# Group-normalised attention combined with a modulated deformable convolution over four images

A Trainium2 kernel in raw Bass, and a series of changes to it. Each change is traced through the code, then its result is given.

The kernel walks four images of eight 512-position steps each. `prepare` normalises an image and builds its keys and values, and each step then runs attention, the offset convolution and the sampling of earlier tiles. PE fills a two-slot PSUM `ring`; readers on ACT and DVE release a slot through `ring_free`, and `ring_full` counts the fills. Pool gathers eight of the nine taps by indirect DMA, with small "rest" additions into `carrier` between the gathers, while the ninth tap is computed densely from `fx` by `columns_of_group` on PE and `dense_group` on DVE. SP issues the loads of constants, images, steps and `fx` and the stores of `out` from `feat_old`, and explicit semaphores order dependent work between engines and inside DVE.

## The inputs

The reference program's inputs, by name, type and shape:

~~~text
x: float32 [4, 128, 64, 64]
L0_conv_norm_w: float32 [128]
L0_conv_norm_b: float32 [128]
L0_conv_qkv_w: float32 [384, 128]
L0_conv_qkv_b: float32 [384]
L0_conv_proj_w: float32 [128, 128]
L0_conv_proj_b: float32 [128]
L1_conv_feat_s: float32 [4, 128, 64, 64]
L1_conv_W_off: float32 [128, 256, 1, 1]
L1_conv_W_om: float32 [216, 128, 3, 3]
L1_conv_b_om: float32 [216]
L1_conv_W_dcn: float32 [128, 128, 3, 3]
L1_conv_b_dcn: float32 [128]
~~~

## The kernel

This version passes the check below. Parts that the changes do not touch are left out, as marked.

~~~python
import numpy as np
import concourse.bass as bass
from concourse import mybir
from contextlib import ExitStack
B, C, HEIGHT, WIDTH = 4, 128, 64, 64
N = HEIGHT * WIDTH
HEADS = 4
HD = C // HEADS
GN_GROUP = 4
GROUPS, TAPS = 8, 9
GC = C // GROUPS
SAMPLES = GROUPS * TAPS
QB = 512
SUB = QB // 128
STEPS_B = N // QB
STEPS = B * STEPS_B
KT = N // 128
PADW = WIDTH + 2
TABLE_TILES = -(-((HEIGHT + 1) * PADW) // 128)
TABLE_ROWS = TABLE_TILES * 128
FEAT_ROWS = TABLE_ROWS + PADW + 2
CORNERS = (0, 1, PADW, PADW + 1)
PATCH = len(CORNERS) * GC
OMC = 3 * SAMPLES
EPS = 1e-5
SCALE = float(HD) ** -0.5
ROUND = 12582912.0
USE_GN = 2
USE_K = N // 1024
USE_V = KT // 8
USES_KV = USE_GN + USE_K + USE_V
USE_Q = 1
USE_MAX = SUB * HEADS * (N // 1024)
USE_M = 2
USE_S = KT * 2
DENSE = 1
PICKED = TAPS - DENSE
PARTS = 4
CUTS = tuple(min(2 * part, PICKED) for part in range(PARTS + 1))
LAST_TAPS = CUTS[PARTS] - CUTS[PARTS - 1] + DENSE
USE_D = DENSE * (2 + GROUPS)
KT_TILE = KT // SUB
USES_PLAIN = USE_Q + USE_MAX + USE_M + USE_S + 1
USES_ATT = USES_PLAIN + SUB * USE_D
HALF = HEIGHT // 2
PART_ROWS = ((0, 1, 0, 1), (2, 0))
QPART_ROWS = ((0, 0, 1, 1), (0, 2))
USES_OM = SUB // 2
RUN, RESTS = 2, 3
STEP_COLS = SUB + 1
assert USES_KV % 2 == 0 and USES_PLAIN % 2 == 0 and USE_D % 2 == 0 and USES_OM % 2 == 0
assert KT_TILE == GROUPS and DENSE <= 2
DVE_KV, DVE_ATT, DVE_OM, DVE_POINTS, DVE_SAMPLE = 14, 9, 2, 11, 2
EXP_PARTS = (1, 4, 7, 10, 13, 16, 19, 22, 25, 28, 31)
def build(nc, x, fs, fpad, wq, wk, wv, wproj, woff, wom, wdcn, cols, bv, bom, ident, grp,
          base, steps, g8, out):
    f32, bf16, i32 = mybir.dt.float32, mybir.dt.bfloat16, mybir.dt.int32
    ACT, ALU, AX = mybir.ActivationFunctionType, mybir.AluOpType, mybir.AxisListType
    patches = [nc.dram_tensor(f"patches{b}", (TABLE_ROWS * GROUPS, PATCH), f32, kind="Internal").ap() for b in range(B)]
    k_parts = nc.dram_tensor("k_parts", (3, C, N), bf16, kind="Internal").ap()
    q_parts = nc.dram_tensor("q_parts", (3, C, QB), bf16, kind="Internal").ap()
    with ExitStack() as ctx:
        def sb(name, shape, dt=f32):
            return ctx.enter_context(nc.sbuf_tensor(name, shape, dt))
        def ps(name, shape):
            return ctx.enter_context(nc.psum_tensor(name, shape, f32))
        def sem(name):
            return ctx.enter_context(nc.semaphore(name))
# ... lines 69 to 103 left out
        ROW_A, ROW_B = 0, 4
# ... lines 105 to 107 left out
        lu = sb("lu", [128, SUB, 2, SAMPLES, 2])
        idx = sb("idx", [128, SUB, SAMPLES], i32)
        g = sb("g", [128, PARTS, 2 * GROUPS, PATCH])
        val = sb("val", [128, 2 * C])
        vt = sb("vt", [128, LAST_TAPS, 128])
        rl = sb("rl", [128, 128])
        carrier = sb("carrier", [128, 2 + PICKED * GROUPS // RUN * RESTS])
        fx = sb("fx", [128, HALF, C])
        dpos = sb("dpos", [128, SUB, 2, DENSE * GROUPS])
        hats = sb("hats", [128, DENSE * GROUPS * (128 + HEIGHT)])
        hx = hats[:, 0:DENSE * GROUPS * 128]
        hy = hats[:, DENSE * GROUPS * 128:]
        dval = sb("dval", [128, 2, DENSE * C])
        minus_x = sb("minus_x", [128, 1])
        plus_x = base_s[:, SAMPLES + 4 * GROUPS:SAMPLES + 4 * GROUPS + 1]
        ring = [ps(f"ring{i}", [128, 2, 512]) for i in range(2)]
        ps_o, ps_l = ps("ps_o", [128, 512]), ps("ps_l", [128, 512])
        ps_x = [ps(f"ps_x{i}", [128, 512]) for i in range(2)]
        turned, aligned = ps_x[0], ps_x[1][:, 0:128]
        consts_loaded, act_setup, dve_setup = sem("consts_loaded"), sem("act_setup"), sem("dve_setup")
        x_loaded, patch_copied, patch_stored = sem("x_loaded"), sem("patch_copied"), sem("patch_stored")
        patch_loaded = [sem("patch_loaded0"), sem("patch_loaded1")]
        gn_stats, std_ready, xn_ready = sem("gn_stats"), sem("std_ready"), sem("xn_ready")
        k_high, k_spilled, k_loaded = sem("k_high"), sem("k_spilled"), sem("k_loaded")
        q_spilled, q_loaded, projected, feat_ready = sem("q_spilled"), sem("q_loaded"), sem("projected"), sem("feat_ready")
# ... lines 133 to 143 left out
        dve_sample, dve_feats, dve_dense = sem("dve_sample"), sem("dve_feats"), sem("dve_dense")
        carrier_set, carried, rested = sem("carrier_set"), sem("carried"), sem("rested")
        block = ctx.enter_context(nc.Block())
        const_loads = [(wq_s, wq), (wk_s, wk), (wv_s, wv), (wproj_s, wproj),
                       (woff_s, woff), (wom_s, wom), (wdcn_s, wdcn), (cols_s, cols), (bv_s, bv), (bom_s, bom),
                       (ident_s, ident), (grp_s, grp), (base_s, base), (steps_s, steps), (g8_s, g8)]
        Q_LOADS = len(QPART_ROWS[0]) + len(QPART_ROWS[1])
        K_LOADS = USE_K * (len(PART_ROWS[0]) + len(PART_ROWS[1]))
        CONSTS = 16 * len(const_loads)
        def positive(value):
            return not isinstance(value, int) or value > 0
        def before_kv(b, k):
            return b * (USES_KV // 2 + STEPS_B * (USES_OM // 2)) + halves_before(b * STEPS_B) + k // 2
        def dense_tiles(s):
            if not isinstance(s, int):
                return (0, 1, 2, 3)
            return tuple(t for t in range(SUB) if s > 0 and 0 <= tile_number(s - 1, t) < STEPS * SUB)
        def halves_before(s):
            if not isinstance(s, int) or 2 <= s <= STEPS:
                return s * (USES_ATT // 2) - 5 * USE_D // 2
            if s > STEPS:
                return halves_before(STEPS) + len(dense_tiles(STEPS)) * USE_D // 2
            return s * (USES_PLAIN // 2)
        def uses_in(s):
            plain = 0 if isinstance(s, int) and s >= STEPS else USES_PLAIN
            return plain + len(dense_tiles(s)) * USE_D
        def before_att(s, b, k):
            oms = STEPS if isinstance(s, int) and s > STEPS else s
            return halves_before(s) + oms * (USES_OM // 2) + b * (USES_KV // 2) + USES_KV // 2 + k // 2
        def before_om(s, b, k):
            return halves_before(s) + uses_in(s) // 2 + b * (USES_KV // 2) + USES_KV // 2 + s * (USES_OM // 2) + k // 2
# ... lines 175 to 182 left out
        def score_use(s, kt, pair):
            t, j = divmod(kt, KT_TILE)
            dense = t in dense_tiles(s)
            return first_use(s, kt) + (2 * DENSE if dense and j == 0 else 0) + (2 * pair if dense else pair)
        def dense_use(s, t, j, d):
            spread = (0, 1) if isinstance(s, int) and s >= STEPS else (1, 2)
            return first_use(s, t * KT_TILE + j) + (2 * DENSE if j == 0 else 0) + spread[0] + spread[1] * d
# ... lines 190 to 197 left out
        def tile_number(s, t):
            return s * SUB + (t - 1)
        def uses_of(s, t):
            return s if t == 0 else s + 1
        def wait_slot_free(eng, before, k):
            if positive(before):
                eng.wait_ge(ring_free[k % 2], before)
        def wait_slot_read(eng, before, k):
            eng.wait_ge(ring_free[k % 2], before + 1)
        def wait_slot_full(eng, before, k):
            eng.wait_ge(ring_full, before * 2 + (k % 2 + 1))
        class InOrder:
            def __init__(self, eng, semaphore, first):
                self.eng, self.sem, self.first, self.n = eng, semaphore, first, 0
            def __call__(self, instruction):
                instruction.then_inc(self.sem, 1)
                self.n += 1
                self.eng.wait_ge(self.sem, self.first + self.n)
        def does(s):
            if not isinstance(s, int):
                return True, True, (0, 1, 2), True, True
            tiles = tuple(t for t in range(3) if 0 <= tile_number(s - 1, t) < STEPS * SUB) if s > 0 else ()
            return s < STEPS, s <= STEPS, tiles, 2 <= s, 1 <= s <= STEPS
        def om_uses(s):
            return 1 if isinstance(s, int) and s == STEPS else USES_OM
        def walk(eng, prepare, step, apart):
            prepare(0)
            for s in range(4):
                step(s, 0, s == 1)
            with eng.Fori(4, STEPS_B) as s:
                step(s, 0, False)
            with eng.Fori(1, B) as b:
                prepare(b)
                for i in range(apart):
                    step(b * STEPS_B + i, b, i == 1)
                with eng.Fori(apart, STEPS_B) as i:
                    step(b * STEPS_B + i, b, False)
            for s in range(STEPS, STEPS + 2):
                step(s, B - 1, False)
        @block.sync
        def _(sp):
            for dst, src in const_loads:
                sp.dma_start(dst[:], src).then_inc(consts_loaded, 16)
            def prepare(b):
                if positive(b):
                    sp.wait_ge(p_used, b * (STEPS_B * KT))
                sp.dma_start(xb.rearrange("p (s n) -> p s n", s=STEPS_B),
                             x[bass.ds(b * STEPS_B, STEPS_B), :, :].rearrange("s c n -> c s n")).then_inc(x_loaded, 16)
                for c in range(USE_K):
                    u, n = USE_GN + c, slice(c * 1024, (c + 1) * 1024)
                    wait_slot_read(sp, before_kv(b, u), u)
                    sp.dma_start(k_parts[:, :, n].rearrange("a c n -> c a n"), k_made).then_inc(k_spilled, 16)
                    sp.wait_ge(k_spilled, b * (16 * USE_K) + 16 * (c + 1))
                    for dst, parts in zip((k1, k2), PART_ROWS):
                        for r, part in enumerate(parts):
                            sp.dma_start(dst[r * HD:(r + 1) * HD, :, n],
                                         k_parts[part, :, n].rearrange("(h d) n -> d h n", d=HD)).then_inc(k_loaded, 16)
            def step(s, b, fresh):
                attend, _, _, late, _ = does(s)
                if attend:
                    if positive(s):
                        sp.wait_ge(dve_att, s * DVE_ATT)
                    sp.dma_start(xs[:, :], x[bass.ds(s, 1), :, :].rearrange("s c n -> c (s n)")).then_inc(tile_loaded, 16)
                    sp.dma_start(fs_s[:, :], fs[bass.ds(s, 1), :, :].rearrange("s c n -> c (s n)")).then_inc(tile_loaded, 16)
                    wait_slot_read(sp, before_att(s, b, 0), 0)
                    sp.dma_start(q_parts.rearrange("a c n -> c a n"), q_made).then_inc(q_spilled, 16)
                    sp.wait_ge(q_spilled, s * 16 + 16)
                    for dst, parts in zip((q1, q2), QPART_ROWS):
                        for r, part in enumerate(parts):
                            sp.dma_start(dst[r * HD:(r + 1) * HD, :, :],
                                         q_parts[part, :, :].rearrange("(h d) n -> d h n", d=HD)).then_inc(q_loaded, 16)
                if fresh:
                    if positive(b):
                        k = dense_use(s, 0, GROUPS - 1, DENSE - 1)
                        wait_slot_full(sp, before_att(s, b, k), k)
                    for i in range(2):
                        rows = slice((i * HALF + 1) * PADW, ((i + 1) * HALF + 1) * PADW)
                        sp.dma_start(fx[i * WIDTH:(i + 1) * WIDTH, :, :],
                                     fpad[bass.ds(b, 1), rows, :].rearrange("o (y x) c -> x (o y) c", x=PADW)[1:1 + WIDTH])\
                            .then_inc(fx_loaded, 16)
                if late:
                    sp.wait_ge(relu_used, (s - 1) * SUB)
                    sp.dma_start(out[bass.ds(s - 2, 1), :, :].rearrange("s c n -> c (s n)"), feat_old[:, :])\
                        .then_inc(out_stored, 16)
            walk(sp, prepare, step, 2)
            sp.wait_ge(out_stored, 16 * STEPS)
        @block.gpsimd
        def _(pool):
            def carry_waits(n):
                if positive(n):
                    pool.wait_ge(carried, n)
                nc.gpsimd.tensor_tensor(carrier[:, 1:2], carrier[:, 0:1], carrier[:, 0:1], ALU.add)\
                    .then_inc(carried, 1)
            nc.gpsimd.memset(carrier[:, 0:1], 0.0).then_inc(carrier_set, 1)
            pool.wait_ge(carrier_set, 1)
            def table_ready(b):
                pool.wait_ge(patch_stored, (b + 1) * (16 * TABLE_TILES))
            def gather(b, u, t):
                n = tile_number(u, t)
                for part in range(PARTS):
                    if part == 0:
                        pool.wait_ge(idx_ready[t], uses_of(u, t))
                        if positive(n):
                            pool.wait_ge(rested, n)
                    used = part_number(u, t, part) - PARTS + 1
                    if positive(used):
                        pool.wait_ge(val_ready, used)
                    carry_waits(part_number(u, t, part))
                    for j in range(CUTS[part] * GROUPS, CUTS[part + 1] * GROUPS):
                        if j % RUN == 0:
                            for r in range(1 if j == CUTS[part] * GROUPS else 0, RESTS):
                                col = 2 + j // RUN * RESTS + r
                                last = nc.gpsimd.tensor_tensor(carrier[:, col:col + 1], carrier[:, 0:1], carrier[:, 0:1],
                                                               ALU.add)
                            if j + RUN == PICKED * GROUPS:
                                last.then_inc(rested, 1)
                        nc.gpsimd.indirect_dma_start(
                            out=g[:, part, j - CUTS[part] * GROUPS, :], out_offset=None, in_=patches[b],
                            in_offset=bass.IndirectOffsetOnAxis(ap=idx[:, t, j:j + 1], axis=0),
                        ).then_inc(gathered[part], 16)
            for b in range(B):
                if b > 0:
                    gather(b - 1, b * STEPS_B, 0)
                table_ready(b)
                for t in range(1, SUB):
                    gather(b, b * STEPS_B, t)
                with pool.Fori(b * STEPS_B + 1, (b + 1) * STEPS_B) as u:
                    for t in range(SUB):
                        gather(b, u, t)
            gather(B - 1, STEPS, 0)
        @block.scalar
        def _(act):
            act.wait_ge(consts_loaded, CONSTS)
            nc.scalar.copy(ident_b[:, :], ident_s[:, :]).then_inc(act_setup, 1)
            nc.scalar.mul(woff_s[:, 1, :], woff_s[:, 1, :], 2.0).then_inc(act_setup, 1)
            def prepare(b):
                act.wait_ge(gn_stats, b * 3 + 3)
                nc.scalar.activation(std_g, var_g, ACT.Sqrt).then_inc(std_ready, 1)
                for c in range(USE_K):
                    u = USE_GN + c
                    wait_slot_full(act, before_kv(b, u), u)
                    spilled = b * (16 * USE_K) + 16 * c
                    if positive(spilled):
                        act.wait_ge(k_spilled, spilled)
                    nc.scalar.activation(k_made[:, 0, :], ring[u % 2][:, :, :].rearrange("p i n -> p (i n)"), ACT.Identity,
                                         bias=k_bias).then_inc(k_high, 1)
# ... lines 344 to 347 left out
            def make_patches(b, j):
                act.wait_ge(patch_loaded[j % 2], 64 * (b * TABLE_TILES // 2 + j // 2 + 1))
                if b * TABLE_TILES + j > 0:
                    act.wait_ge(patch_stored, 16 * (b * TABLE_TILES + j))
                nc.scalar.copy(patch_out[:, :, :, :].rearrange("p g k c -> p k g c"),
                               patch_in[:, j % 2, :, :].rearrange("p k (g c) -> p k g c", g=GROUPS)).then_inc(patch_copied, 1)
# ... lines 354 to 364 left out
            def make_hats(s, b, t):
                for d in range(DENSE):
# ... lines 367 to 370 left out
                    nc.scalar.activation(wide, ring[k % 2][:, :, :].rearrange("p i n -> p (i n)"), ACT.Abs,
                                         bias=plus_x, scale=-1.0).then_inc(ring_free[k % 2], 1)
                    k = hat_use(s, t, d, 1)
                    wait_slot_full(act, before_att(s, b, k), k)
                    nc.scalar.activation(high, ring[k % 2][:, 0, :], ACT.Abs).then_inc(ring_free[k % 2], 1)
                for axis in range(2):
                    k = hat_use(s, t, DENSE - 1, axis)
                    wait_slot_read(act, before_att(s, b, k), k)
                nc.scalar.activation(hats[:, :], hats[:, :], ACT.Relu, bias=ones_s[:, 0:1], scale=-1.0).then_inc(hats_ready, 1)
            def exps(s, b, kt):
                if kt % KT_TILE == 0 and kt // KT_TILE in dense_tiles(s):
                    make_hats(s, b, kt // KT_TILE)
                for pair in range(2):
                    u = score_use(s, kt, pair)
                    n = 2 * kt + pair
                    wait_slot_full(act, before_att(s, b, u), u)
                    used = s * KT + (kt - 1)
                    if positive(used):
                        act.wait_ge(p_used, used)
                    nc.scalar.activation(p[:, n % 4, :, :], ring[u % 2][:, :, :], ACT.Exp, scale=SCALE)\
                        .then_inc(ring_free[u % 2], 1)
                if isinstance(s, int) and s < B:
                    for j in range(kt * TABLE_TILES // KT, (kt + 1) * TABLE_TILES // KT):
                        make_patches(s, j)
            def finish_tile(n):
                act.wait_ge(vt_used, n * PARTS + PARTS)
                if positive(n):
                    act.wait_ge(relu_used, n)
                nc.scalar.activation(rl[:, :], aligned, ACT.Relu, bias=dcn_b).then_inc(relu_done, 1)
            def sample_part(s, t, part):
                n, m = tile_number(s, t), part_number(s, t, part)
                if part == 0 and positive(n):
                    finish_tile(n - 1)
                width = 128 * (LAST_TAPS if part == PARTS - 1 else CUTS[part + 1] - CUTS[part])
                act.wait_ge(val_turned, m + 1)
                if positive(m):
                    act.wait_ge(vt_used, m)
                nc.scalar.copy(vt[:, 0:width // 128, :].rearrange("p k n -> p (k n)"), turned[:, 0:width]).then_inc(vt_ready, 1)
            def step(s, b, fresh):
                attend, offsets, sample, late, _ = does(s)
                if attend:
                    head(s, b)
                if late:
                    for part in range(PARTS - 1 if attend else PARTS):
                        sample_part(s - 2, 3, part)
                if attend:
                    for kt in range(KT):
                        exps(s, b, kt)
                        if late and kt == 0:
                            sample_part(s - 2, 3, PARTS - 1)
                        for t, part in parts_at(s, kt - 1):
                            sample_part(s - 1, t, part)
                    u = uses_in(s) - 1
                    for t, part in parts_at(s, KT - 1):
                        sample_part(s - 1, t, part)
                    wait_slot_full(act, before_att(s, b, u), u)
                    nc.scalar.copy(ofs[:, :], ring[u % 2][:, 1, :]).then_inc(ring_free[u % 2], 1)
                else:
                    for t in dense_tiles(s):
                        make_hats(s, b, t)
                        for part in range(PARTS):
                            if t < 2 or t == 2 and part < PARTS - 1:
                                sample_part(s - 1, t, part)
                if offsets:
                    for k in range(om_uses(s)):
                        wait_slot_read(act, before_om(s, b, k), k)
                    nc.scalar.activation(om[:, :, 2 * SAMPLES:], om[:, :, 2 * SAMPLES:], ACT.Exp, scale=-1.0)\
                        .then_inc(exp_ready, 1)
                if 2 in sample:
                    sample_part(s - 1, 2, PARTS - 1)
            walk(act, prepare, step, 0)
            finish_tile(STEPS * SUB - 1)
        @block.tensor
        def _(pe):
            pe.wait_ge(consts_loaded, CONSTS)
            pe.wait_ge(act_setup, 2)
            pe.wait_ge(dve_setup, 2)
            mm, tr = nc.tensor.matmul, nc.tensor.transpose
            def prepare(b):
                for u in range(USE_GN):
                    wait_slot_free(pe, before_kv(b, u), u)
                    pe.wait_ge(gn_stats, b * 3 + u + 1)
                    mm(ring[u][:, 0, 0:1], grp_s[:, :], (mean_c[:, 0:1], stat2)[u], start=True, stop=True)\
                        .then_inc(ring_full, 1)
                pe.wait_ge(xn_ready, b + 1)
                for c in range(USE_K):
                    u = USE_GN + c
                    wait_slot_free(pe, before_kv(b, u), u)
                    for i in range(2):
                        lo = (2 * c + i) * 512
                        last = mm(ring[u % 2][:, i, :], wk_s[:, :], xb[:, lo:lo + 512], start=True, stop=True)
                    last.then_inc(ring_full, 1)
                for c in range(USE_V):
                    u = USE_GN + USE_K + c
                    wait_slot_free(pe, before_kv(b, u), u)
                    for i in range(8):
                        lo = (8 * c + i) * 128
                        last = mm(ring[u % 2][:, i // 4, (i % 4) * 128:(i % 4 + 1) * 128], xb[:, lo:lo + 128], wv_s[:, :],
                                  start=True, stop=True)
                    last.then_inc(ring_full, 1)
            def queries(s, b):
                pe.wait_ge(xn_tile, s + 1)
                wait_slot_free(pe, before_att(s, b, 0), 0)
                mm(ring[0][:, 0, :], wq_s[:, :], xn[:, :], start=True, stop=True).then_inc(ring_full, 1)
            def scores_for_max(s, b, sub0, sub1):
                for sub in range(sub0, sub1):
                    for h in range(HEADS):
                        for c in range(4):
                            u = USE_Q + (sub * HEADS + h) * 4 + c
                            wait_slot_free(pe, before_att(s, b, u), u)
                            for i in range(2):
                                lo = (2 * c + i) * 512
# ... lines 483 to 485 left out
            def max_to_rows(s, b):
                pe.wait_ge(max_ready, s + 1)
                for k in range(USE_M):
                    u = USE_Q + USE_MAX + k
                    wait_slot_free(pe, before_att(s, b, u), u)
                    for i in range(2):
                        for h in range(HEADS):
# ... lines 493 to 495 left out
                for k in range(USE_M):
                    u = USE_Q + USE_MAX + k
                    wait_slot_read(pe, before_att(s, b, u), u)
            def scores_of_pair(s, b, kt, pair):
                u = score_use(s, kt, pair)
                wait_slot_free(pe, before_att(s, b, u), u)
                n = slice(kt * 128, (kt + 1) * 128)
                for i in range(2):
# ... lines 504 to 577 left out
            def align(n, part):
                pe.wait_ge(vt_ready, n * PARTS + part + 1)
                if part == 0 and positive(n):
                    pe.wait_ge(relu_done, n)
                taps = tuple(range(CUTS[part], TAPS if part == PARTS - 1 else CUTS[part + 1]))
                for i, tap in enumerate(taps):
                    last = mm(aligned, wdcn_s[:, tap, :], vt[:, i, :], start=tap == 0, stop=tap == TAPS - 1)
                last.then_inc(vt_used, 1)
            def sample_part(s, t, part):
                n, m = tile_number(s, t), part_number(s, t, part)
                if part > 0:
                    align(n, part - 1)
                elif positive(n):
                    align(n - 1, PARTS - 1)
                pe.wait_ge(val_ready, m + 1)
                if positive(m):
                    pe.wait_ge(vt_ready, m)
                picked = CUTS[part + 1] - CUTS[part]
                for i in range(picked):
                    last = tr(turned[:, i * 128:(i + 1) * 128], val[:, i * 128:(i + 1) * 128], ident_s[:, :])
                if part == PARTS - 1:
                    for d in range(DENSE):
                        last = tr(turned[:, (picked + d) * 128:(picked + d + 1) * 128], dval[:, t % 2, d * C:(d + 1) * C],
                                  ident_s[:, :])
                last.then_inc(val_turned, 1)
            def step(s, b, fresh):
                attend, offsets, sample, late, _ = does(s)
                if attend:
                    queries(s, b)
                    pe.wait_ge(q_loaded, s * (16 * Q_LOADS) + 16 * Q_LOADS)
                    pe.wait_ge(k_loaded, b * (16 * K_LOADS) + 16 * K_LOADS)
                    for sub in range(SUB):
                        scores_for_max(s, b, sub, sub + 1)
                        if late and sub > 0:
                            sample_part(s - 2, 3, sub - 1)
                    max_to_rows(s, b)
                    scores(s, b, 0, fresh)
                    if late:
                        sample_part(s - 2, 3, PARTS - 1)
                    for kt in range(KT):
                        if kt + 1 < KT:
                            scores(s, b, kt + 1, fresh)
                        weigh(s, b, kt)
                        for t, part in parts_at(s, kt):
                            sample_part(s - 1, t, part)
                    project(s, b)
                else:
                    if late:
                        for part in range(PARTS):
                            sample_part(s - 2, 3, part)
                    for t in dense_tiles(s):
                        distances(s, b, t)
                        for j in range(GROUPS):
                            for d in range(DENSE):
                                columns_of_group(s, b, t, j, d, fresh)
                        for part in range(PARTS):
                            if t < 2 or t == 2 and part < PARTS - 1:
                                sample_part(s - 1, t, part)
                if offsets:
                    offset_conv(s, b)
                if 2 in sample:
                    sample_part(s - 1, 2, PARTS - 1)
            walk(pe, prepare, step, 2)
            align(STEPS * SUB - 1, PARTS - 1)
        @block.vector
        def _(dve):
            V = nc.vector
            V.memset(win[:, :, :, :], 0.0)
            V.memset(feat_new[:, :], 0.0)
            V.memset(ofs[:, :], 0.0)
            V.memset(k2[64:67, :, :], 1.0)
            V.memset(ones_s[:, :], 1.0).then_inc(dve_setup, 1)
            dve.wait_ge(dve_setup, 1)
            dve.wait_ge(consts_loaded, CONSTS)
            V.tensor_scalar(minus_x[:, :], plus_x, -1.0, None, ALU.mult).then_inc(dve_setup, 1)
            def split(then, src, bias, made, rest):
                then(V.scalar_tensor_tensor(rest, src, bias, made[:, 0, :], ALU.add, ALU.subtract))
                then(V.tensor_copy(made[:, 1, :], rest))
                return V.tensor_sub(made[:, 2, :], rest, made[:, 1, :])
            def prepare(b):
                then = InOrder(dve, dve_kv, b * DVE_KV)
                dve.wait_ge(x_loaded, b * 16 + 16)
                for c in range(STEPS_B):
                    last = V.bn_stats(bns[:, c, :], xb[:, c * QB:(c + 1) * QB])
                then(last)
                V.memset(gn[:, 15:16], 0.0)
                V.bn_aggr(mean_c, bns[:, :, :].rearrange("p c d -> p (c d)")).then_inc(gn_stats, 1)
                wait_slot_full(dve, before_kv(b, 0), 0)
                V.tensor_copy(mean_g, ring[0][:, 0, 0:1]).then_inc(ring_free[0], 1)
                wait_slot_read(dve, before_kv(b, 0), 0)
                then(V.tensor_sub(dif, mean_c[:, 0:1], mean_g))
                V.scalar_tensor_tensor(stat2, dif, dif, mean_c[:, 1:2], ALU.mult, ALU.add).then_inc(gn_stats, 1)
                wait_slot_full(dve, before_kv(b, 1), 1)
                V.tensor_copy(var_g, ring[1][:, 0, 0:1]).then_inc(ring_free[1], 1)
                wait_slot_read(dve, before_kv(b, 1), 1)
                V.tensor_scalar(var_g, var_g, EPS, None, ALU.add).then_inc(gn_stats, 1)
                dve.wait_ge(std_ready, b + 1)
                then(V.reciprocal(gain, std_g))
                then(V.tensor_mul(gain, gain, norm_w))
                then(V.tensor_mul(dif, mean_g, gain))
                then(V.tensor_sub(shift, norm_b, dif))
                V.tensor_scalar(xb, xb, gain, shift, ALU.mult, ALU.add).then_inc(xn_ready, 1)
                for c in range(USE_K):
                    u = USE_GN + c
                    dve.wait_ge(k_high, b * USE_K + c + 1)
                    split(then, ring[u % 2][:, :, :].rearrange("p i n -> p (i n)"), k_bias, k_made, k_rest)\
                        .then_inc(ring_free[u % 2], 1)
                    wait_slot_read(dve, before_kv(b, u), u)
                dve.wait_ge(k_spilled, b * (16 * USE_K) + 16 * USE_K)
                for c in range(USE_V):
                    u = USE_GN + USE_K + c
                    wait_slot_full(dve, before_kv(b, u), u)
                    V.tensor_tensor(v[:, 8 * c:8 * c + 8, :], ring[u % 2][:, :, :].rearrange("p i (k n) -> p (i k) n", n=128),
                                    bv_s[:, :].unsqueeze(1).to_broadcast([128, 8, 128]), ALU.add).then_inc(ring_free[u % 2], 1)
                assert then.n == DVE_KV, then.n
            def queries(s, b, then):
                dve.wait_ge(tile_loaded, s * 32 + 32)
                V.tensor_scalar(xn[:, :], xs[:, :], gain, shift, ALU.mult, ALU.add).then_inc(xn_tile, 1)
                dve.wait_ge(q_high, s + 1)
                split(then, ring[0][:, 0, :], q_bias, q_made, q_rest).then_inc(ring_free[0], 1)
            def maxima(s, b, sub0, sub1):
                for n in range(sub0 * HEADS, sub1 * HEADS):
                    for c in range(4):
                        u = USE_Q + n * 4 + c
                        wait_slot_full(dve, before_att(s, b, u), u)
                        V.tensor_reduce(mx[:, n, c:c + 1], ring[u % 2][:, :, :], AX.XY, ALU.max).then_inc(ring_free[u % 2], 1)
            def split_max(s, b, then):
                for u in (USE_Q + USE_MAX - 2, USE_Q + USE_MAX - 1):
                    wait_slot_read(dve, before_att(s, b, u), u)
                then(V.tensor_reduce(nm[:, :], mx[:, :, :], AX.X, ALU.max, negate=True))
                for part in range(2):
# ... lines 709 to 744 left out
            def offsets_out(s, b, then):
                fill_window(s)
                for k in range(om_uses(s)):
                    wait_slot_full(dve, before_om(s, b, k), k)
                    V.tensor_tensor(om[:, 2 * k:2 * k + 2, :], ring[k % 2][:, :, 0:OMC],
                                    bom_s[:, :].unsqueeze(1).to_broadcast([128, 2, OMC]), ALU.add).then_inc(ring_free[k % 2], 1)
                dve.wait_ge(exp_ready, s + 1)
                m = om[:, :, 2 * SAMPLES:]
# ... lines 753 to 779 left out
            def sample_part(s, t, part):
                n, m = tile_number(s, t), part_number(s, t, part)
                if part == 1 and positive(n):
                    if t == 2:
                        move_features(s + 1)
                    add_tile(n - 1, (t - 1) % SUB)
                then = InOrder(dve, dve_sample, m * DVE_SAMPLE)
                if positive(m):
                    dve.wait_ge(vt_ready, m)
                j0, j1 = CUTS[part] * GROUPS, CUTS[part + 1] * GROUPS
                w4 = turned[:, 512 - 4 * (j1 - j0):512]
                then(V.tensor_tensor(w4.rearrange("p (j a b) -> p j a b", a=2, b=2),
                                     lu[:, t, 0, j0:j1, :].unsqueeze(3).to_broadcast([128, j1 - j0, 2, 2]),
                                     lu[:, t, 1, j0:j1, :].unsqueeze(2).to_broadcast([128, j1 - j0, 2, 2]), ALU.mult))
                dve.wait_ge(gathered[part], (n + 1) * (16 * (j1 - j0)))
                picked = g[:, part, 0:j1 - j0, :]
                patch = picked.rearrange("p j (k c) -> p (j k) c", c=GC)
                then(V.tensor_tensor(patch, patch, w4.unsqueeze(2).to_broadcast([128, (j1 - j0) * 4, GC]), ALU.mult))
                V.tensor_reduce(val[:, 0:(j1 - j0) * GC].rearrange("p (j c) -> p j c", c=GC),
                                picked.rearrange("p j (k c) -> p j c k", c=GC), AX.X, ALU.add).then_inc(val_ready, 1)
            def add_tile(n, t):
                dve.wait_ge(relu_done, n + 1)
                first = (t - 1) % SUB * 128
                V.tensor_add(feat_old[:, first:first + 128], feat_old[:, first:first + 128], rl[:, :]).then_inc(relu_used, 1)
            def dense_group(s, b, t, j):
                n = tile_number(s - 1, t)
                for d in range(DENSE):
                    k = dense_use(s, t, j, d)
                    then = InOrder(dve, dve_dense, (n * GROUPS + j) * DENSE + d)
                    wait_slot_full(dve, before_att(s, b, k), k)
                    if j == 0 and d == 0 and positive(n - 1):
                        dve.wait_ge(val_turned, (n - 1) * PARTS)
                    at = d * GROUPS + j
                    cells = ring[k % 2][:, :, :].rearrange("p i (y c) -> p (i y) c", c=GC)
                    then(V.tensor_tensor(cells, cells, hy[:, at * HEIGHT:(at + 1) * HEIGHT].unsqueeze(2).to_broadcast([128, HEIGHT, GC]),
                                         ALU.mult))
                    V.tensor_reduce(dval[:, t % 2, at * GC:(at + 1) * GC], cells.rearrange("p y c -> p c y"), AX.X, ALU.add)\
                        .then_inc(ring_free[k % 2], 1)
                if j == GROUPS - 1:
                    for back in ((j, 0), (j, 1)) if DENSE == 2 else ((j - 1, 0), (j, 0)):
                        k = dense_use(s, t, *back)
                        wait_slot_read(dve, before_att(s, b, k), k)
                    masked = dval[:, t % 2, :].rearrange("p (j c) -> p j c", c=GC)
                    V.tensor_tensor(masked, masked, om[:, t, 2 * SAMPLES + PICKED * GROUPS:].unsqueeze(2)
                                    .to_broadcast([128, DENSE * GROUPS, GC]), ALU.mult)
            def move_features(s):
                then = InOrder(dve, dve_feats, s - 1)
                if not isinstance(s, int) or s > 1:
                    dve.wait_ge(out_stored, (s - 1) * 16)
                then(V.tensor_copy(feat_old[:, :], feat_new[:, :]))
            def step(s, b, fresh):
                attend, offsets, sample, late, _ = does(s)
                att = InOrder(dve, dve_att, s * DVE_ATT)
                omt = InOrder(dve, dve_om, s * DVE_OM)
                if attend:
                    queries(s, b, att)
                    for sub in range(SUB):
                        maxima(s, b, sub, sub + 1)
                        if late:
                            sample_part(s - 2, 3, sub)
                    split_max(s, b, att)
                    if (1 <= s) if isinstance(s, int) else True:
                        points(s - 1, 3)
                    for kt in range(KT):
                        if kt // KT_TILE in dense_tiles(s):
                            dense_group(s, b, kt // KT_TILE, kt % KT_TILE)
                        for t, part in parts_at(s, kt):
                            sample_part(s - 1, t, part)
                    project(s, b, att)
                    new_features(s, b)
                    shift_window(s, att)
                else:
                    for part in range(PARTS):
                        sample_part(s - 2, 3, part)
                    if s == STEPS:
                        points(s - 1, 3)
                    for t in dense_tiles(s):
                        for j in range(GROUPS):
                            dense_group(s, b, t, j)
                        for part in range(PARTS):
                            if t < 2 or t == 2 and part < PARTS - 1:
                                sample_part(s - 1, t, part)
                    if offsets:
                        V.tensor_copy(win[:, :, ROW_A:ROW_A + 3, :], win[:, :, ROW_B + 6:ROW_B + 9, :])
                if offsets:
                    offsets_out(s, b, omt)
                    for t in range(2):
                        if exists(s, t):
                            points(s, t)
                if 2 in sample:
                    sample_part(s - 1, 2, PARTS - 1)
                if (s < STEPS) if isinstance(s, int) else True:
                    points(s, 2)
                assert not attend or att.n == DVE_ATT, att.n
                assert not offsets or omt.n == DVE_OM, omt.n
            walk(dve, prepare, step, 0)
            add_tile(STEPS * SUB - 1, 0)
def _steps(a):
    return a.reshape(B, C, STEPS_B, QB).transpose(0, 2, 1, 3).reshape(STEPS, C, QB)
def _constants():
    part = np.arange(128)
    ident = np.eye(128, dtype=np.float32)
    grp = (part[:, None] // GN_GROUP == part[None, :] // GN_GROUP).astype(np.float32) / GN_GROUP
    tap = np.arange(SAMPLES) // GROUPS
    group = np.arange(SAMPLES) % GROUPS
    base = np.concatenate([(part // WIDTH)[:, None] - 1 + tap // 3, (part % WIDTH)[:, None] - 1 + tap % 3], 1)
    step = np.zeros((STEPS + 1, STEP_COLS), np.float32)
    for s in range(STEPS + 1):
# ... lines 888 to 891 left out
def kernel(x, L0_conv_norm_w, L0_conv_norm_b, L0_conv_qkv_w, L0_conv_qkv_b, L0_conv_proj_w, L0_conv_proj_b,
# ... lines 893 to 917 left out
    for name, a in arrays.items():
        ins[f"in_{name}"] = np.ascontiguousarray(a)
        args.append(nc.dram_tensor(f"in_{name}", a.shape, mybir.dt.from_np(a.dtype), kind="ExternalInput").ap())
    out = nc.dram_tensor("out", (STEPS, C, QB), mybir.dt.float32, kind="ExternalOutput").ap()
# ... lines 922 to 925 left out
~~~

## The check

Each version is built for the chip and then run in the instruction-level simulator with its race detector on. The run must end, and the outputs must be finite and agree with the reference within bounds. A version can fail by a data race (a PSUM bank conflict among them), a semaphore race, a deadlock, NaN or inf, wrong values, a read of memory that it has not written, or a refusal by the build. The simulator fills memory that was never written with NaN and refuses most reads of bytes that still belong to an earlier tile.

## Change 1, to the kernel above

~~~diff
--- before.py
+++ after.py
@@ -43,10 +43,16 @@
 USES_PLAIN = USE_Q + USE_MAX + USE_M + USE_S + 1
 USES_ATT = USES_PLAIN + SUB * USE_D
 HALF = HEIGHT // 2
+PICKS = PICKED * GROUPS
+V_COLS = 6 * HD
+HEAD_COLS = (0, HD, 4 * HD, 3 * HD)
+HEAD_ROWS = (0, 2 * HD, 0, 2 * HD)
+OUT_ROWS = (0, 3 * HD, HD, 2 * HD)
+SUM_ROWS = (HD, 2 * HD, 0, 3 * HD)
 PART_ROWS = ((0, 1, 0, 1), (2, 0))
 QPART_ROWS = ((0, 0, 1, 1), (0, 2))
 USES_OM = SUB // 2
-RUN, RESTS = 2, 3
+RUN, RESTS = 1, 2
 STEP_COLS = SUB + 1
 assert USES_KV % 2 == 0 and USES_PLAIN % 2 == 0 and USE_D % 2 == 0 and USES_OM % 2 == 0
 assert KT_TILE == GROUPS and DENSE <= 2
@@ -117,6 +123,7 @@
         hats = sb("hats", [128, DENSE * GROUPS * (128 + HEIGHT)])
         hx = hats[:, 0:DENSE * GROUPS * 128]
         hy = hats[:, DENSE * GROUPS * 128:]
+        cells = sb("cells", [128, GC, HEIGHT])
         dval = sb("dval", [128, 2, DENSE * C])
         minus_x = sb("minus_x", [128, 1])
         plus_x = base_s[:, SAMPLES + 4 * GROUPS:SAMPLES + 4 * GROUPS + 1]
@@ -805,20 +812,20 @@
                 n = tile_number(s - 1, t)
                 for d in range(DENSE):
                     k = dense_use(s, t, j, d)
-                    then = InOrder(dve, dve_dense, (n * GROUPS + j) * DENSE + d)
                     wait_slot_full(dve, before_att(s, b, k), k)
                     if j == 0 and d == 0 and positive(n - 1):
                         dve.wait_ge(val_turned, (n - 1) * PARTS)
                     at = d * GROUPS + j
-                    cells = ring[k % 2][:, :, :].rearrange("p i (y c) -> p (i y) c", c=GC)
-                    then(V.tensor_tensor(cells, cells, hy[:, at * HEIGHT:(at + 1) * HEIGHT].unsqueeze(2).to_broadcast([128, HEIGHT, GC]),
-                                         ALU.mult))
-                    V.tensor_reduce(dval[:, t % 2, at * GC:(at + 1) * GC], cells.rearrange("p y c -> p c y"), AX.X, ALU.add)\
-                        .then_inc(ring_free[k % 2], 1)
+                    columns = ring[k % 2][:, :, :].rearrange("p i (y c) -> p c (i y)", c=GC)
+                    high = hy[:, at * HEIGHT:(at + 1) * HEIGHT].unsqueeze(1).to_broadcast([128, GC, HEIGHT])
+                    summed = (n * GROUPS + j) * DENSE + d
+                    if positive(summed):
+                        dve.wait_ge(dve_dense, summed)
+                    V.tensor_tensor(cells[:, :, :], columns, high, ALU.mult).then_inc(ring_free[k % 2], 1)
+                    wait_slot_read(dve, before_att(s, b, k), k)
+                    V.tensor_reduce(dval[:, t % 2, at * GC:(at + 1) * GC], cells[:, :, :], AX.X, ALU.add).then_inc(dve_dense, 1)
                 if j == GROUPS - 1:
-                    for back in ((j, 0), (j, 1)) if DENSE == 2 else ((j - 1, 0), (j, 0)):
-                        k = dense_use(s, t, *back)
-                        wait_slot_read(dve, before_att(s, b, k), k)
+                    dve.wait_ge(dve_dense, (n + 1) * (DENSE * GROUPS))
                     masked = dval[:, t % 2, :].rearrange("p (j c) -> p j c", c=GC)
                     V.tensor_tensor(masked, masked, om[:, t, 2 * SAMPLES + PICKED * GROUPS:].unsqueeze(2)
                                     .to_broadcast([128, DENSE * GROUPS, GC]), ALU.mult)
~~~

The change has `dense_group` write the product of ring slot and `hy` into a new SBUF tensor `cells`, release the slot at the multiply, count reduces on `dve_dense`, set `RUN, RESTS` to 1, 2 and add constants. Two things are to be checked: whether each multiply into `cells` follows the end of the reduce that last read it, and whether `gather` stays within `carrier` and orders its rewrites by `rested`.

`dense_group` takes tiles n = 0 to 127 in order, eight groups each with `DENSE` = 1, and each `V.tensor_reduce` there adds one to `dve_dense`. Before group j of tile n, n * 8 + j reduces stand ahead, which is `summed`. The wait on it lets the multiply write `cells` only after the last of them has ended; the first group has `summed` 0 and no reader ahead. `wait_slot_read` puts each reduce behind its own multiply, the one release of that ring use, so PE may refill the slot while the reduce reads SBUF. At j = 7 the wait for (n + 1) * 8 covers the whole half of `dval`.

`carrier` has 2 + 64 * 2 = 130 columns, and j = 63 with r = 1 gives `col` 129, the last one. `rested` rises once per tile, at j + 1 == 64. Tile n waits for n in part 0. The Trainium skill's TensorE page makes each Q7 core a strict FIFO, so that final rest ends after all earlier rests, and each rest column is rewritten only behind the wait.

Verdict: it passes the check.

Result: the version passed the check.

## Change 2, on top of change 1

This one passes the check and is taken as given; a later change starts from it.

~~~diff
--- before.py
+++ after.py
@@ -43,16 +43,10 @@
 USES_PLAIN = USE_Q + USE_MAX + USE_M + USE_S + 1
 USES_ATT = USES_PLAIN + SUB * USE_D
 HALF = HEIGHT // 2
-PICKS = PICKED * GROUPS
-V_COLS = 6 * HD
-HEAD_COLS = (0, HD, 4 * HD, 3 * HD)
-HEAD_ROWS = (0, 2 * HD, 0, 2 * HD)
-OUT_ROWS = (0, 3 * HD, HD, 2 * HD)
-SUM_ROWS = (HD, 2 * HD, 0, 3 * HD)
 PART_ROWS = ((0, 1, 0, 1), (2, 0))
 QPART_ROWS = ((0, 0, 1, 1), (0, 2))
 USES_OM = SUB // 2
-RUN, RESTS = 1, 2
+RUN, RESTS = 2, 3
 STEP_COLS = SUB + 1
 assert USES_KV % 2 == 0 and USES_PLAIN % 2 == 0 and USE_D % 2 == 0 and USES_OM % 2 == 0
 assert KT_TILE == GROUPS and DENSE <= 2
~~~

## Change 3, on top of change 2

~~~diff
--- before.py
+++ after.py
@@ -812,9 +812,6 @@
                     at = d * GROUPS + j
                     columns = ring[k % 2][:, :, :].rearrange("p i (y c) -> p c (i y)", c=GC)
                     high = hy[:, at * HEIGHT:(at + 1) * HEIGHT].unsqueeze(1).to_broadcast([128, GC, HEIGHT])
-                    summed = (n * GROUPS + j) * DENSE + d
-                    if positive(summed):
-                        dve.wait_ge(dve_dense, summed)
                     V.tensor_tensor(cells[:, :, :], columns, high, ALU.mult).then_inc(ring_free[k % 2], 1)
                     wait_slot_read(dve, before_att(s, b, k), k)
                     V.tensor_reduce(dval[:, t % 2, at * GC:(at + 1) * GC], cells[:, :, :], AX.X, ALU.add).then_inc(dve_dense, 1)
~~~

The change removes `summed` and the wait on `dve_dense` that stood before the multiply into `cells` in `dense_group`. Two things are to be checked: whether another wait orders each multiply's write of `cells` behind the preceding `tensor_reduce`'s read of it, and whether the wait on `dve_dense` at `j == GROUPS - 1` still covers all writes of `dval` that the masking multiply reads.

The multiply of group j + 1 writes all of `cells`, and the reduce of group j, ahead of it on the DVE queue, reads all of it. That reduce's one increment goes to `dve_dense`. The multiply now stands behind `wait_slot_full`, on `ring_full`, which PE raises for a filled slot, and `val_turned` is waited for only at `j == 0`. `ring_free` says nothing of the reduce, because the multiply raises it. A `sample_part` can fall between groups, but three tiles of four parts are at most 12 calls against 32 groups in a full step, so groups do follow each other directly.

The Trainium skill's VectorE page calls the flush after an op a start-to-start gap, not a data-visibility fence. The write of `cells` is thus unordered against the preceding read: a data race.

At `j == GROUPS - 1` the wait for (n + 1) * 8 still counts eight reduces per tile, so the masking multiply sees `dval` complete. It also guards the passage to the next tile, but not the seven passages inside one.

Verdict: it fails with a data race.

Result: the version failed with a data race.

~~~text
RaceCondition: Single-core race (core 0)
WRITE(cells) without proper synchronization with prior op READ(cells) which is DVE instruction #260, but this WRITE is only synchronized with DVE instructions through #259.
Prior Instruction I-25488 : DVE TensorReduce wait:S[ring_free0]>=116 out=[dt.float32@dval_set+128:[[256, 128], [1, 16]]] in=[dt.float32@cells_set:[[1024, 128], [64, 16], [1, 64]]] op=AluOpType.add axis=AxisListType.X  update:S[dve_dense]++1
Current Instruction I-25490 : DVE TensorTensor wait:S[ring_full]>=234 out=[dt.float32@cells_set:[[1024, 128], [1, 1024]]] in=[dt.float32@ring1_set:[[1024, 128], [1, 16], [16, 64]], dt.float32@hats_set+1088:[[1536, 128], [0, 16], [1, 64]]] op=AluOpType.mult  update:S[ring_free1]++1
~~~

## Change 4, to the kernel above

~~~diff
--- before.py
+++ after.py
@@ -153,7 +153,7 @@
         def positive(value):
             return not isinstance(value, int) or value > 0
         def before_kv(b, k):
-            return b * (USES_KV // 2 + STEPS_B * (USES_OM // 2)) + halves_before(b * STEPS_B) + k // 2
+            return b * (USES_KV // 2 + STEPS_B * (USES_ATT // 2 + USES_OM // 2)) + k // 2
         def dense_tiles(s):
             if not isinstance(s, int):
                 return (0, 1, 2, 3)
@@ -220,7 +220,7 @@
             return s < STEPS, s <= STEPS, tiles, 2 <= s, 1 <= s <= STEPS
         def om_uses(s):
             return 1 if isinstance(s, int) and s == STEPS else USES_OM
-        def walk(eng, prepare, step, apart):
+        def walk(eng, prepare, step):
             prepare(0)
             for s in range(4):
                 step(s, 0, s == 1)
@@ -228,9 +228,9 @@
                 step(s, 0, False)
             with eng.Fori(1, B) as b:
                 prepare(b)
-                for i in range(apart):
+                for i in range(2):
                     step(b * STEPS_B + i, b, i == 1)
-                with eng.Fori(apart, STEPS_B) as i:
+                with eng.Fori(2, STEPS_B) as i:
                     step(b * STEPS_B + i, b, False)
             for s in range(STEPS, STEPS + 2):
                 step(s, B - 1, False)
@@ -266,6 +266,10 @@
                         for r, part in enumerate(parts):
                             sp.dma_start(dst[r * HD:(r + 1) * HD, :, :],
                                          q_parts[part, :, :].rearrange("(h d) n -> d h n", d=HD)).then_inc(q_loaded, 16)
+                if late:
+                    sp.wait_ge(relu_used, (s - 1) * SUB)
+                    sp.dma_start(out[bass.ds(s - 2, 1), :, :].rearrange("s c n -> c (s n)"), feat_old[:, :])\
+                        .then_inc(out_stored, 16)
                 if fresh:
                     if positive(b):
                         k = dense_use(s, 0, GROUPS - 1, DENSE - 1)
@@ -275,11 +279,7 @@
                         sp.dma_start(fx[i * WIDTH:(i + 1) * WIDTH, :, :],
                                      fpad[bass.ds(b, 1), rows, :].rearrange("o (y x) c -> x (o y) c", x=PADW)[1:1 + WIDTH])\
                             .then_inc(fx_loaded, 16)
-                if late:
-                    sp.wait_ge(relu_used, (s - 1) * SUB)
-                    sp.dma_start(out[bass.ds(s - 2, 1), :, :].rearrange("s c n -> c (s n)"), feat_old[:, :])\
-                        .then_inc(out_stored, 16)
-            walk(sp, prepare, step, 2)
+            walk(sp, prepare, step)
             sp.wait_ge(out_stored, 16 * STEPS)
         @block.gpsimd
         def _(pool):
@@ -438,7 +438,7 @@
                         .then_inc(exp_ready, 1)
                 if 2 in sample:
                     sample_part(s - 1, 2, PARTS - 1)
-            walk(act, prepare, step, 0)
+            walk(act, prepare, step)
             finish_tile(STEPS * SUB - 1)
         @block.tensor
         def _(pe):
@@ -637,7 +637,7 @@
                     offset_conv(s, b)
                 if 2 in sample:
                     sample_part(s - 1, 2, PARTS - 1)
-            walk(pe, prepare, step, 2)
+            walk(pe, prepare, step)
             align(STEPS * SUB - 1, PARTS - 1)
         @block.vector
         def _(dve):
@@ -872,7 +872,7 @@
                     points(s, 2)
                 assert not attend or att.n == DVE_ATT, att.n
                 assert not offsets or omt.n == DVE_OM, omt.n
-            walk(dve, prepare, step, 0)
+            walk(dve, prepare, step)
             add_tile(STEPS * SUB - 1, 0)
 def _steps(a):
     return a.reshape(B, C, STEPS_B, QB).transpose(0, 2, 1, 3).reshape(STEPS, C, QB)
~~~

The change rewrites the count in `before_kv`, peels two steps per image on every engine that calls `walk`, and moves the `out` store ahead of the `fresh` block. Two things are to be checked: whether `before_kv` equals the ring uses actually made before each image, and whether `relu_used` can reach `(s - 1) * SUB` in a `fresh` step before the `fx` loads are issued.

`before_kv(1, 0)` now gives 5 + 8 * (86 + 1) = 701 earlier uses per slot. The uses made before image 1 are 10 in `prepare(0)`, 132 in step 0, which has no dense tile, 132 + 3 * 10 in step 1, 6 * 172 in steps 2 to 7, and 8 * 2 for the offsets: 1352, or 676 per slot. The formula counts five dense tiles that never ran, 5 * 10 / 2 = 25 too many.

In `prepare(1)` PE stands at `wait_slot_free` for `ring_free[0]` at 701, and it holds 676. DVE has raised `gn_stats` to 4 with `V.bn_aggr` and waits for `ring_full` at 701 * 2 + 1 = 1403, which stands at 1352 until PE fills. The copy into `mean_g` that would release slot 0 is behind that wait. ACT needs `gn_stats` at 6, and both missing increments follow on DVE. SP waits for `ring_free[0]` at 703. The circle is closed: deadlock.

The moved store first meets a `fresh` step with `late` true at step 9, after `prepare(1)`, so its wait there is never reached. Peeling keeps the step order.

Verdict: it deadlocks.

Result: the version deadlocked.

~~~text
DeadlockException: Deadlock detected!
simulate(): machine quiescent with 7 timeline(s) still parked — deadlock:
  Core 0: DVE waits for PE, PE waits for ACT, ACT waits for DVE.
  The program has branches, so an instruction said to be still to come may never run.
  Core 0: DVE is stuck at I-29907 (TensorCopy, kernel.py:666): ring_full (Sem118) is 1352 and must be >= 1403. PE I-21758 (Matmult, kernel.py:453) would add 1, but comes 1 instruction after I-35104, where PE is stuck; 582 more instructions would add to it.
  Core 0: PE is stuck at I-35104 (FusedRegOps, just before kernel.py:453): ring_free0 (Sem119) is 676 and must be >= 701. ACT I-13437 (Activation, kernel.py:375) would add 1, but comes 31 instructions after I-13331, where ACT is stuck; 291 more instructions would add to it.
[cut]
~~~
